# Gated cross-attention over heads with top-1 routed expert feed-forward layers

A Trainium2 kernel in raw Bass, and a series of changes to it. Each change is traced through the code, then its result is given.

The kernel works on pairs of 128-token tiles. Each compute engine runs its own program over the same sequence of slots, and slot k prepares pair k + 1, attends for pair k, finishes the output of pair k - 1 and routes pair k - 2. The tensor queue projects, transposes and multiplies into the PSUM buffers `pr`, `qg`, `tr` and `so`; the vector, scalar and Pool queues move, normalise and exponentiate, and Pool scatters the rows to DRAM by indirect DMA. A second loop fetches routed rows in blocks and applies the chosen expert to each. Nothing is scheduled automatically: counting semaphores such as `k_done`, `score_done`, `om_done` and `routed` carry the order between queues.

## The inputs

The reference program's inputs, by name, type and shape:

~~~text
x: float32 [8, 512, 256]
ctx_1024: float32 [8, 512, 256]
g_xattn: float32 [1]
g_ffn: float32 [1]
L0_xattn_Wq: float32 [256, 256]
L0_xattn_Wk: float32 [256, 256]
L0_xattn_Wv: float32 [256, 256]
L0_xattn_Wo: float32 [256, 256]
L0_ffn_Wg: float32 [256, 8]
L0_ffn_bg: float32 [8]
L0_ffn_W1: float32 [8, 256, 256]
L0_ffn_b1: float32 [8, 256]
L0_ffn_W2: float32 [8, 256, 256]
L0_ffn_b2: float32 [8, 256]
~~~

## The kernel

This version passes the check below. Parts that the changes do not touch are left out, as marked.

~~~python
from contextlib import ExitStack
import concourse.bass as bass
from concourse import mybir
ALU = mybir.AluOpType
ACT = mybir.ActivationFunctionType
AX = mybir.AxisListType
F32 = mybir.dt.float32
BF16 = mybir.dt.bfloat16
I32 = mybir.dt.int32
U32 = mybir.dt.uint32
P = 128
D = 256
KC = D // P
H = 16
EPS = 1e-5
GB = 4
T8 = 8
T_DVE = 2
E = 8
DE = D + E
RING = 8
ROW = D + 4
C_ID, C_TRI, C_MASK, C_REV, C_BASE, C_TRI8 = 0, P, 2 * P, 2 * P + 8, 2 * P + 16, 2 * P + 24
C_TOK = C_TRI8 + 64
C_NUM = C_TOK + 32
C_BLK = C_NUM + E * 32
C_END = C_BLK + 4
def wait(eng, sem, value):
    if isinstance(value, int) and value <= 0:
        return
    eng.wait_ge(sem, value)
def wait_apart(eng, sem, value, passed):
    if isinstance(value, int) and value <= 0:
        return
    eng.wait_ge(sem, value)
    eng.sem_inc(passed, 1)
class Steps:
    def __init__(self, eng, sem, call, per_call):
        self.eng, self.sem, self.base, self.per, self.at = eng, sem, call * per_call, per_call, 0
    def then(self, ins, passed=None):
        ins.then_inc(self.sem, 1)
        self.at += 1
        assert self.at <= self.per
        if passed is None:
            self.eng.wait_ge(self.sem, self.base + self.at)
        else:
            wait_apart(self.eng, self.sem, self.base + self.at, passed)
def flamingo_block(nc, x, x_t, ctx_t, g_x, g_f, w_kv, w_qg, w_o, wo_t, bg, w1b, w2, b2, consts, out):
    tokens = x.shape[0]
    tiles = tokens // P
    pairs = tiles // 2
    region = P + tokens
    blocks = tiles + E - 1
    x_v = x.rearrange("(p j) d -> p j d", p=P)
    rows = nc.dram_tensor("routed_rows", (E * region, ROW), F32).ap()
    with ExitStack() as stack:
        def sb(name, shape, dt=F32):
            return stack.enter_context(nc.sbuf_tensor("sb_" + name, shape, dt))
        def ps(name, shape):
            return stack.enter_context(nc.psum_tensor("ps_" + name, shape, F32))
        def sem(name):
            return stack.enter_context(nc.semaphore(name))
# ... lines 63 to 81 left out
        ve = sb("ve", [P, 2])
        rstd = sb("rstd", [P, 2])
        xt = sb("xt", [P, KC, 2, P])
        q_n = sb("q_n", [P, 2, D])
        xg = sb("xg", [P, pairs, 2, E])
        y_q = sb("y_q", [P, 32, H])
        y_k = sb("y_k", [P, 32, H])
        y_v = sb("y_v", [P, 32, H])
        qt = sb("qt", [P, 32, H])
        kt = sb("kt", [P, 32, H])
        vt = sb("vt", [P, 32, H])
        kb = sb("kb", [P, 32, T8, H])
        vb = sb("vb", [P, 32, T8, H])
        mx = sb("mx", [P, 2, 32])
        pe_x = sb("pe_x", [P, 2, 512])
        sm = sb("sm", [P, 2, 32])
        rs = sb("rs", [P, 2, 32])
        rt = sb("rt", [P, 2, 32])
        at = sb("at", [P, 2, GB, 4, H])
        om = sb("om", [P, 2, H, 32])
        cn = sb("cn", [P, 2, H, H])
        ot = sb("ot", [P, KC, 2, P])
        xs = sb("xs", [P, 2, ROW])
        st1 = sb("st1", [P, 2, 6])
        ve1 = sb("ve1", [P, 2])
        lg = sb("lg", [P, 2, E])
        lm = sb("lm", [P, 2])
        le = sb("le", [P, 2, E])
        lw = sb("lw", [P, 2])
        oh = sb("oh", [P, 2, E])
        oh_b = sb("oh_b", [P, 2, E], BF16)
        base = sb("base", [P, E])
        rb = sb("rb", [P, 2, E])
        tot = sb("tot", [P, 2, E])
        pos = sb("pos", [P, 2])
        pos_i = sb("pos_i", [P, 2], U32)
        pad_row = sb("pad_row", [P, ROW])
        nbm = sb("nbm", [P, E, 32])
        nb = sb("nb", [P, E])
        cmm = sb("cmm", [P, E, E])
        cum = sb("cum", [P, 2, E])
        org = sb("org", [P, E])
        fin = sb("fin", [P, E])
        past = sb("past", [P, 2, E])
        mine = sb("mine", [P, 2, E])
# ... lines 127 to 134 left out
        w1_sb = [sb(f"w1_{i}", [P, KC * D + KC]) for i in range(RING)]
        xb = [sb(f"xb_{i}", [P, ROW]) for i in range(RING)]
        xbn = [sb(f"xbn_{i}", [P, D]) for i in range(2)]
        xbt = [sb(f"xbt_{i}", [P, KC, P]) for i in range(2)]
# ... lines 139 to 162 left out
        at_done, at_out = sem("at_done"), sem("at_out")
        sum_done, inv_done, rt_done = sem("sum_done"), sem("inv_done"), sem("rt_done")
        av_done = sem("av_done")
        om_done = sem("om_done")
        cn_done, ot_done, ot_out, wo_done = sem("cn_done"), sem("ot_done"), sem("ot_out"), sem("wo_done")
        res_step, res_var, res_pow = sem("res_step"), sem("res_var"), sem("res_pow")
        pick_step, oh_done, rank_done = sem("pick_step"), sem("oh_done"), sem("rank_done")
        pos_step, rank_read, pos_done = sem("pos_step"), sem("rank_read"), sem("pos_done")
        routed = sem("routed")
        pad_in = sem("pad_in")
        tab_step, tab_done = sem("tab_step"), sem("tab_done")
        lap_done, lap_spread = sem("lap_done"), sem("lap_spread")
        xb_in = [sem(f"xb_in{i}") for i in range(RING)]
        w1_in = [sem(f"w1_in{i}") for i in range(RING)]
        xbn_done, xbt_done, xbt_out = sem("xbn_done"), sem("xbt_done"), sem("xbt_out")
        h_done, gelu_done = sem("h_done"), sem("gelu_done")
        y_done, yb_done, yf_done = sem("y_done"), sem("yb_done"), sem("yf_done")
        stored = [sem(f"stored{i}") for i in range(2)]
        ident = cst[:, C_ID:C_ID + P]
        block = stack.enter_context(nc.Block())
        def slots(eng, pre, slot):
            pre()
            slot(0)
            slot(1)
            with eng.Fori(2, pairs - 1) as k:
                slot(k)
            slot(pairs - 1)
            slot(pairs)
            slot(pairs + 1)
        def has(k, shift):
            return not isinstance(k, int) or 0 <= k + shift < pairs
        def block_slots(eng, slot, skew):
            for b in range(RING):
                slot(b, b, 0)
            with eng.Fori(1, blocks // RING) as turn:
                for q in range(RING):
                    slot(RING * turn + q, q, turn)
            for b in range(blocks - blocks % RING, blocks + skew):
                slot(b, b % RING, b // RING)
        def fetch_w1(eng, b, q):
            ex = eng.value_load(tab[0:1, 1, bass.ds(b, 1)], min_val=0, max_val=E - 1)
            wait(eng, gelu_done, b - RING + 1)
            eng.dma_start(w1_sb[q][:], w1b[bass.ds(ex, 1)].rearrange("a p f -> p (a f)")).then_inc(w1_in[q], 16)
        @block.sync
        def _(sp):
            def load_x(n):
                sp.wait_ge(x_in, 16 * n)
                sp.dma_start(x_sb[:, bass.ds(2 * n, 2), :], x_v[:, bass.ds(2 * n, 2), :]).then_inc(x_in, 16)
            def load(n):
                if has(n, 1):
                    load_x(n + 1)
                sp.wait_ge(v_done, n)
                sp.dma_start(ct[:].rearrange("p a b c -> p (a b c)"),
                             ctx_t[bass.ds(n, 1)].rearrange("a p f -> p (a f)")).then_inc(ct_in, 16)
                sp.wait_ge(q_done, n)
                sp.dma_start(xt[:].rearrange("p a b c -> p (a b c)"),
                             x_t[bass.ds(n, 1)].rearrange("a p f -> p (a f)")).then_inc(xt_in, 16)
# ... lines 220 to 235 left out
            sp.dma_start(rows.rearrange("(e r) w -> r e w", e=E)[0:P],
                         pad_row[:].unsqueeze(1).broadcast_to([P, E, ROW])).then_inc(pad_in, 16)
            sp.dma_start(w2_sb[:], w2).then_inc(late_in, 16)
            sp.dma_start(b2_sb[:].rearrange("p e d -> p (e d)"), b2.partition_broadcast(P)).then_inc(late_in, 16)
            with sp.Fori(3, pairs - 1) as n:
                load(n)
            load(pairs - 1)
            sp.wait_ge(tab_done, 1)
            sp.wait_ge(routed, 32 * pairs)
            sp.wait_ge(pad_in, 16)
            def fetch(b, q, turn):
                row = sp.value_load(tab[0:1, 0, bass.ds(b, 1)], min_val=0, max_val=(E - 1) * region + tokens)
                wait(sp, yf_done, b - RING + 1)
                sp.dma_start(xb[q][:], rows[bass.ds(row, P), :]).then_inc(xb_in[q], 16)
                if not isinstance(b, int) or b >= RING:
                    fetch_w1(sp, b, q)
            block_slots(sp, fetch, 0)
# ... lines 253 to 255 left out
        def _(pe):
            def project(src, w, dst, width, done):
                for s in range(2):
                    for kc in range(KC):
                        last = pe.matmul(dst[:, s * 512:s * 512 + width] if width > D else dst[:, s * D:(s + 1) * D],
                                         lhsT=src[:, kc, s, :], rhs=w[:, kc, :],
                                         start=(kc == 0), stop=(kc == KC - 1))
                last.then_inc(done, 1)
            def pr_read(n, out_sem):
                if isinstance(n, int) and n < 3:
                    wait(pe, out_sem, n)
                else:
                    pe.wait_ge(res_step, 3 * (n - 3) + 1)
            def project_k(n):
                pe.wait_ge(ct_in, 16 * (n + 1))
                pr_read(n, yk_out)
                project(ct, wkv[:, 0], pr[:, 512:1024], D, k_done)
            def project_v(n):
                pr_read(n, yv_out)
                project(ct, wkv[:, 1], pr[:, 0:512], D, v_done)
            def project_q(n):
                pe.wait_ge(xt_in, 16 * (n + 1))
                wait(pe, qn_done, n)
                wait(pe, yq_out, n)
                wait(pe, rank_read, n - 2)
                project(xt, wqg_c, qg, DE, q_done)
            def transpose_y(y, bank, done):
                for g in range(GB):
                    last = pe.transpose(tr[bank][:, g * P:(g + 1) * P],
                                        y[:, T8 * g:T8 * (g + 1), :].rearrange("p t h -> p (t h)"), ident)
                last.then_inc(done, 1)
            def transpose_k(n):
                pe.wait_ge(yk_out, n + 1)
                wait(pe, qt_out, n)
                transpose_y(y_k, 0, kt_done)
            def transpose_v(n):
                pe.wait_ge(yv_out, n + 1)
                wait(pe, vt_out, n)
                wait(pe, ot_out, n - 1)
                transpose_y(y_v, 1, vt_done)
            def transpose_q(n):
                pe.wait_ge(yq_out, n + 1)
                pe.wait_ge(kt_out, n + 1)
                wait(pe, at_out, 2 * n - 1)
                transpose_y(y_q, 0, qt_done)
            def scores(n):
                pe.wait_ge(qt_out, n + 1)
                pe.wait_ge(kb_done, 2 * n + 2)
                if isinstance(n, int) and n == 0:
                    pe.wait_ge(zero_ok, 1)
                for s in range(2):
                    wait(pe, om_done, 2 * n - 1 + s if not isinstance(n, int) or n > 0 else 0)
                    for g in range(GB):
                        for c in range(4):
                            i = (g * 4 + c) * 2 + s
                            q = s * 512 + g * P
                            last = pe.matmul(so[32 * c:32 * c + H, q:q + P], lhsT=qt[:, i, :],
                                             rhs=kb[:, i, :, :].rearrange("p t j -> p (t j)"),
                                             start=True, stop=True)
                    last.then_inc(score_done, 1)
            def transpose_a(n, more):
                for s in range(2):
                    pe.wait_ge(exp_done, 2 * n + s + 1)
                    if more:
                        pe.wait_ge((kt_out, vt_out)[s], n + 2)
                    elif s == 1:
                        pe.wait_ge(ot_out, n)
                    for g in range(GB):
                        last = pe.transpose(tr[s][:, g * P:(g + 1) * P],
                                            pe_x[:, s, g * P:(g + 1) * P], ident)
                    last.then_inc(at_done, 1)
            def values(n, s):
                pe.wait_ge(vb_done, n + 1)
                pe.wait_ge(at_out, 2 * n + s + 1)
# ... lines 330 to 334 left out
                                         rhs=vb[:, i, :, :].rearrange("p t h -> p (t h)"),
                                         start=True, stop=True)
                last.then_inc(av_done, 1)
            def transpose_o(n):
                pe.wait_ge(cn_done, n + 1)
                for kc in range(KC):
                    for s in range(2):
                        q = (kc * 2 + s) * P
                        last = pe.transpose(tr[1][:, q:q + P],
                                            cn[:, s, 8 * kc:8 * kc + 8, :].rearrange("p h i -> p (h i)"), ident)
                last.then_inc(ot_done, 1)
            def project_o(n, more):
                pe.wait_ge(ot_out, n + 1)
                if more:
                    pe.wait_ge(yv_out, n + 3)
                    pe.wait_ge(yk_out, n + 3)
                project(ot, wog, pr, DE, wo_done)
            def ranks(n):
                pe.wait_ge(oh_done, n + 1)
                rhs = oh_b[:].rearrange("p s e -> p (s e)")
                pe.matmul(rank_ps[:, 0:2 * E], lhsT=tri[:], rhs=rhs, start=True, stop=True)
                pe.matmul(rank_ps[:, 2 * E:4 * E], lhsT=ones[:], rhs=rhs, start=True, stop=True).then_inc(rank_done, 1)
            def slot(k):
                more = has(k, 1)
                first = isinstance(k, int) and k == 0
                if isinstance(k, int) and k == 1:
                    pe.wait_ge(consts_ok, 1)
                if more and not first:
                    project_k(k + 1)
                if has(k, 0):
                    scores(k)
                if has(k, -1):
                    transpose_o(k - 1)
                if has(k, -2):
                    ranks(k - 2)
                if isinstance(k, int) and k == 0:
                    pe.wait_ge(wog_ok, 1)
                if more:
                    project_v(k + 1)
                    transpose_k(k + 1)
                    project_q(k + 1)
                    transpose_v(k + 1)
                if has(k, -1):
                    project_o(k - 1, more)
                if has(k, 0):
                    transpose_a(k, more)
                if more:
                    transpose_q(k + 1)
                if has(k, 0):
                    values(k, 0)
                    values(k, 1)
            def pre():
                pe.wait_ge(wk_in, 16)
                project_k(0)
                pe.wait_ge(wq_in, 16)
                pe.wait_ge(zero_ok, 1)
                for kc in range(KC):
                    last = pe.matmul(qg[:, 0:DE], lhsT=mean_w[:], rhs=wqg[:, kc, :], start=(kc == 0), stop=(kc == KC - 1))
                last.then_inc(mean_done, 1)
                pe.wait_ge(wv_in, 16)
                project_v(0)
                pe.wait_ge(cst_in, 16)
                transpose_k(0)
                pe.wait_ge(wqg_ok, 1)
                project_q(0)
                transpose_v(0)
                pe.wait_ge(wo_in, 32)
                for hc in range(KC):
                    for kc in range(KC):
                        last = pe.matmul(pr[:, hc * E:(hc + 1) * E], lhsT=wo_sb[:, kc, hc * P:(hc + 1) * P],
                                         rhs=wqg_c[:, kc, D:DE], start=(kc == 0), stop=(kc == KC - 1))
                last.then_inc(wog_done, 1)
                project_k(1)
                transpose_q(0)
            slots(pe, pre, slot)
            def transpose_b(b, i):
                pe.wait_ge(xbn_done, b + 1)
                wait(pe, xbt_out, b - 1)
                for kc in range(KC):
                    last = pe.transpose(tr[i][:, kc * P:(kc + 1) * P], xbn[i][:, kc * P:(kc + 1) * P], ident)
                last.then_inc(xbt_done, 1)
            def layer1(b, q, turn):
                i = q % 2
                pe.wait_ge(xbt_out, b + 1)
                pe.wait_ge(w1_in[q], 16 * (turn + 1))
                wait(pe, gelu_done, b - 1)
                for ic in range(KC):
# ... lines 422 to 441 left out
            transpose_b(1, 1)
            def expert_slot(b, q, turn):
                i = q % 2
                known = isinstance(b, int)
                if not known or b < blocks:
                    layer1(b, q, turn)
                if not known or b > 0:
                    layer2(b - 1, 1 - i)
                if not known or b + 2 < blocks:
                    transpose_b(b + 2, i)
            block_slots(pe, expert_slot, 1)
        @block.scalar
        def _(act):
            def scale_q(n):
                act.wait_ge(q_done, n + 1)
                act.wait_ge(ln_pow, n + 1)
                wait(act, yq_out, n)
                for s in range(2):
                    last = act.activation(q_n[:, s, :], qg[:, 512 * s:512 * s + D], ACT.Copy, scale=rstd[:, s:s + 1])
                last.then_inc(qn_done, 1)
            def copy_qt(n):
                act.wait_ge(qt_done, n + 1)
                wait(act, score_done, 2 * n)
                act.copy(qt[:].rearrange("p a b -> p (a b)"), tr[0][:]).then_inc(qt_out, 1)
            def copy_kt(n):
                act.wait_ge(kt_done, n + 1)
                wait(act, kb_done, 2 * n)
                act.copy(kt[:].rearrange("p a b -> p (a b)"), tr[0][:]).then_inc(kt_out, 1)
            def copy_vt(n):
                act.wait_ge(vt_done, n + 1)
                wait(act, vb_done, n)
                act.copy(vt[:].rearrange("p a b -> p (a b)"), tr[1][:]).then_inc(vt_out, 1)
            def spread(dst, src, first, end):
                for t in range(first, end):
                    last = act.activation(dst[:, :, t, :], src[:], ACT.Copy, scale=cst[:, C_MASK + t:C_MASK + t + 1])
                return last
            def spread_k(n, first, end):
                if first == T_DVE:
                    wait(act, score_done, 2 * n)
                    act.wait_ge(kt_out, n + 1)
                last = spread(kb, kt, first, end)
                if end == T8:
                    last.then_inc(kb_done, 1)
            def spread_v(n):
                wait(act, av_done, 2 * n)
                act.wait_ge(vt_out, n + 1)
                spread(vb, vt, 0, T8).then_inc(vb_done, 1)
            def exps(n, s):
                act.wait_ge(sub_done, 2 * n + s + 1)
                act.activation(pe_x[:, s, :], pe_x[:, s, :], ACT.Exp, scale=float(H) ** -0.5).then_inc(exp_done, 1)
            def copy_at(n, s):
                act.wait_ge(at_done, 2 * n + s + 1)
                wait(act, av_done, 2 * n)
                act.copy(at[:, s].rearrange("p g c i -> p (g c) i"),
                         tr[s][:].rearrange("p (q w) -> p q w", w=32)[:, :, 0:H]).then_inc(at_out, 1)
            def copy_ot(n):
                act.wait_ge(ot_done, n + 1)
                wait(act, wo_done, n)
                act.copy(ot[:].rearrange("p a b c -> p (a b c)"), tr[1][:]).then_inc(ot_out, 1)
            def slot(k):
                more = has(k, 1)
                if has(k, 0):
                    spread_v(k)
                    exps(k, 0)
                if has(k, -1):
                    copy_ot(k - 1)
                if has(k, 0):
                    exps(k, 1)
                if more:
                    copy_kt(k + 1)
                    spread_k(k + 1, T_DVE, 4)
                    scale_q(k + 1)
                    copy_vt(k + 1)
                    spread_k(k + 1, 4, 5)
                if has(k, 0):
                    copy_at(k, 0)
                    copy_at(k, 1)
                if more:
                    spread_k(k + 1, 5, 6)
                    copy_qt(k + 1)
                    spread_k(k + 1, 6, T8)
            def pre():
                copy_kt(0)
                spread_k(0, T_DVE, 5)
                scale_q(0)
                spread_k(0, 5, T8)
                copy_vt(0)
                copy_qt(0)
                act.wait_ge(gate_in, 48)
                act.activation(tg[:], gates[:], ACT.Tanh).then_inc(tanh_ok, 1)
            slots(act, pre, slot)
            def expert_slot(b, q, turn):
                i = q % 2
                known = isinstance(b, int)
                if not known or b < blocks:
                    act.wait_ge(h_done, b + 1)
                    wait(act, y_done, b - 1)
# ... lines 539 to 541 left out
                    last.then_inc(gelu_done, 1)
                if not known or b + 2 < blocks:
                    copy_xbt(b + 2, i)
                if known and b + 3 < RING:
                    fetch_w1(act, b + 3, b + 3)
            def copy_xbt(b, i):
                act.wait_ge(xbt_done, b + 1)
                wait(act, h_done, b - 1)
                act.copy(xbt[i][:].rearrange("p a b -> p (a b)"), tr[i][:, 0:KC * P]).then_inc(xbt_out, 1)
# ... lines 551 to 557 left out
        def _(dve):
            def stats_x_1(n):
                dve.wait_ge(x_in, 16 * (n + 1))
                for s in range(2):
                    last = dve.bn_stats(st[:, s, :], x_sb[:, bass.ds(2 * n + s, 1), :].rearrange("p a d -> p (a d)"))
                last.then_inc(ln_step, 1)
            def stats_x_2(n):
                wait_apart(dve, ln_step, 2 * n + 1, passed_dve)
                for s in range(2):
                    last = dve.bn_aggr(mv[:, s, :], st[:, s, :])
                last.then_inc(ln_step, 1)
            def stats_x_3(n):
                dve.wait_ge(ln_step, 2 * n + 2)
                wait(dve, ln_pow, n)
                dve.tensor_scalar(ve[:], mv[:, :, 1], EPS, None, ALU.add).then_inc(ln_var, 1)
            def turn_k(n):
                dve.wait_ge(k_done, n + 1)
                wait(dve, kt_done, n)
                dve.transpose(y_k[:].rearrange("p t h -> p h t"),
                              pr[:, 512:1024].rearrange("p (s h i) -> p h s i", s=2, h=H)).then_inc(yk_out, 1)
            def turn_v(n):
                dve.wait_ge(v_done, n + 1)
                wait(dve, vt_done, n)
                dve.transpose(y_v[:].rearrange("p t j -> p j t"),
                              pr[:, 0:512].rearrange("p (s h j) -> p j s h", s=2, h=H)).then_inc(yv_out, 1)
            def turn_q(n):
                dve.wait_ge(qn_done, n + 1)
                dve.tensor_copy(xg[:, bass.ds(n, 1)].rearrange("p a s e -> p (a s) e"),
                                qg[:].rearrange("p (s c) -> p s c", s=2)[:, :, D:DE])
                wait(dve, qt_done, n)
                dve.transpose(y_q[:].rearrange("p t h -> p h t"),
                              q_n[:].rearrange("p s (h i) -> p h s i", h=H)).then_inc(yq_out, 1)
            def spread_k(n):
                dve.wait_ge(kt_out, n + 1)
                wait(dve, score_done, 2 * n)
                for t in range(T_DVE):
                    last = dve.tensor_scalar(kb[:, :, t, :], kt[:], cst[:, C_MASK + t:C_MASK + t + 1], None, ALU.mult)
                last.then_inc(kb_done, 1)
            def scores_of(s):
                return so[:, 512 * s:512 * (s + 1)].rearrange("p (t j) -> p t j", j=H)
            def largest(n, s):
                dve.wait_ge(score_done, 2 * n + s + 1)
                dve.tensor_reduce(mx[:, s, :], scores_of(s), AX.X, ALU.max).then_inc(max_done, 1)
            def shift(n, s):
                wait(dve, at_done, 2 * n)
                dve.wait_ge(max_done, 2 * n + s + 1)
                dve.tensor_tensor(pe_x[:, s, :].rearrange("p (t j) -> p t j", j=H), scores_of(s),
                                  mx[:, s, :].unsqueeze(2).broadcast_to([P, 32, H]), ALU.subtract).then_inc(sub_done, 1)
            def sums(n, s):
                dve.wait_ge(exp_done, 2 * n + s + 1)
                dve.tensor_reduce(sm[:, s, :], pe_x[:, s, :].rearrange("p (t j) -> p t j", j=H), AX.X, ALU.add).then_inc(sum_done, 1)
            def invert(n):
                dve.wait_ge(sum_done, 2 * n + 2)
                wait(dve, rt_done, n)
                dve.reciprocal(rs[:], sm[:]).then_inc(inv_done, 1)
            def turn_inverse(n):
                dve.wait_ge(inv_done, n + 1)
                wait(dve, cn_done, n)
                dve.transpose(rt[:].rearrange("p s t -> p (s t)"), rs[:].rearrange("p s t -> p (s t)")).then_inc(rt_done, 1)
            def turn_o(n, s):
                wait(dve, cn_done, n)
                dve.wait_ge(av_done, 2 * n + s + 1)
                dve.transpose(om[:, s], so[:, 512 * s:512 * (s + 1)].rearrange("p (t h) -> p h t", h=H)).then_inc(om_done, 1)
            def residual(n):
                step = Steps(dve, res_step, n, 3)
                dve.wait_ge(wo_done, n + 1)
                wait(dve, routed, 32 * n)
                pr_s = pr[:].rearrange("p (s c) -> p s c", s=2)
                dve.scalar_tensor_tensor(xs[:, :, 0:D], pr_s[:, :, 0:D], tg[:, 0:1],
                                         x_sb[:, bass.ds(2 * n, 2), :], ALU.mult, ALU.add)
                step.then(dve.scalar_tensor_tensor(lg[:], pr_s[:, :, D:DE], tg[:, 0:1],
                                                   xg[:, bass.ds(n, 1)].rearrange("p a s e -> p (a s) e"), ALU.mult, ALU.add))
                for s in range(2):
                    last = dve.bn_stats(st1[:, s, :], xs[:, s, 0:D])
                step.then(last, passed_dve)
                for s in range(2):
                    last = dve.bn_aggr(xs[:, s, D:D + 2], st1[:, s, :])
                step.then(last)
                dve.tensor_scalar(ve1[:], xs[:, :, D + 1], EPS, None, ALU.add).then_inc(res_var, 1)
                dve.tensor_copy(xs[:, :, D + 2], cst[:, bass.ds(C_TOK + 2 * n, 2)])
            def wide(ap):
                return ap.unsqueeze(1).broadcast_to([P, 2, E])
            def deep(ap):
                return ap.unsqueeze(2).broadcast_to([P, 2, E])
            def pick_1(n):
                dve.wait_ge(res_pow, n + 1)
                for s in range(2):
                    last = dve.scalar_tensor_tensor(lg[:, s, :], lg[:, s, :], xs[:, s, D + 1:D + 2],
                                                    bg_sb[:], ALU.mult, ALU.add)
                last.then_inc(pick_step, 1)
            def pick_2(n):
                dve.wait_ge(pick_step, 4 * n + 1)
                dve.tensor_reduce(lm[:], lg[:], AX.X, ALU.max).then_inc(pick_step, 1)
            def pick_3(n):
                dve.wait_ge(pick_step, 4 * n + 2)
                for s in range(2):
                    last = dve.scalar_tensor_tensor(le[:, s, :], lg[:, s, :], lm[:, s:s + 1], cst[:, C_REV:C_REV + E],
                                                    ALU.is_equal, ALU.mult)
                last.then_inc(pick_step, 1)
            def pick_4(n):
                dve.wait_ge(pick_step, 4 * n + 3)
                dve.tensor_reduce(lw[:], le[:], AX.X, ALU.max).then_inc(pick_step, 1)
            def pick_5(n):
                dve.wait_ge(pick_step, 4 * n + 4)
                wait(dve, rank_done, n)
                dve.tensor_tensor(oh[:], le[:], deep(lw[:]), ALU.is_equal)
                dve.tensor_tensor(oh_b[:], le[:], deep(lw[:]), ALU.is_equal).then_inc(oh_done, 1)
            def read_ranks(n):
                dve.wait_ge(rank_done, n + 1)
                dve.tensor_copy(tot[:].rearrange("p s e -> p (s e)"), rank_ps[:, 2 * E:4 * E])
                dve.tensor_tensor(rb[:], rank_ps[:, 0:2 * E].rearrange("p (s e) -> p s e", s=2), wide(base[:]),
                                  ALU.add).then_inc(rank_read, 1)
            def place_1(n):
                dve.wait_ge(rank_read, n + 1)
                dve.tensor_tensor(rb[:, 1, :], rb[:, 1, :], tot[:, 0, :], ALU.add)
                dve.tensor_tensor(base[:], base[:], tot[:, 0, :], ALU.add).then_inc(pos_step, 1)
            def place_2(n):
                dve.wait_ge(pos_step, 3 * n + 1)
                dve.tensor_tensor(rb[:], rb[:], oh[:], ALU.mult)
                dve.tensor_tensor(base[:], base[:], tot[:, 1, :], ALU.add).then_inc(pos_step, 1)
            def place_3(n):
                dve.wait_ge(pos_step, 3 * n + 2)
                dve.tensor_reduce(pos[:], rb[:], AX.X, ALU.add).then_inc(pos_step, 1)
            def place_4(n):
                dve.wait_ge(pos_step, 3 * n + 3)
                dve.tensor_copy(pos_i[:], pos[:]).then_inc(pos_done, 1)
            def slot(k):
                if has(k, 1):
                    stats_x_1(k + 1)
                if has(k, -2):
                    pick_4(k - 2)
                if has(k, 0):
                    largest(k, 0)
                if has(k, -2):
                    pick_5(k - 2)
                if has(k, 1):
                    stats_x_2(k + 1)
                if has(k, 0):
                    shift(k, 0)
                    largest(k, 1)
                if has(k, 1):
                    stats_x_3(k + 1)
                    turn_k(k + 1)
                if has(k, 0):
                    shift(k, 1)
                if has(k, -2):
                    read_ranks(k - 2)
                    place_1(k - 2)
                    place_2(k - 2)
                if has(k, 0):
                    sums(k, 0)
                if has(k, -2):
                    place_3(k - 2)
                if has(k, 1):
                    turn_v(k + 1)
                if has(k, -2):
                    place_4(k - 2)
                if has(k, 0):
                    sums(k, 1)
                    invert(k)
                if has(k, 1):
                    turn_q(k + 1)
                if has(k, 0):
                    turn_inverse(k)
                if has(k, 1):
                    spread_k(k + 1)
                if has(k, -1):
                    residual(k - 1)
                if has(k, 0):
                    turn_o(k, 0)
                if has(k, -1):
                    pick_1(k - 1)
                if has(k, 0):
                    turn_o(k, 1)
                if has(k, -1):
                    pick_2(k - 1)
                    pick_3(k - 1)
            def pre():
                step = Steps(dve, setup_step, 0, 3)
                dve.memset(neg_half[:], -0.5)
                dve.memset(ones[:], 1.0)
                dve.memset(mean_w[:], 1.0 / D)
                dve.memset(xs[:], 0.0)
                dve.memset(tab_f[:], 0.0)
                dve.memset(pad_row[:], 0.0)
                step.then(dve.memset(so[:], 0.0))
                dve.memset(pad_row[:, D + 2:D + 3], 2.0 * tokens)
                dve.sem_inc(zero_ok, 1)
                turn_k(0)
                dve.wait_ge(wq_in, 16)
                dve.wait_ge(mean_done, 1)
                dve.tensor_tensor(wqg_c[:], wqg[:], qg[:, 0:DE].unsqueeze(1).broadcast_to([P, KC, DE]),
                                  ALU.subtract).then_inc(wqg_ok, 1)
                stats_x_1(0)
                stats_x_2(0)
                stats_x_3(0)
                turn_v(0)
                dve.wait_ge(cst_in, 16)
                spread_k(0)
                turn_q(0)
                dve.tensor_copy(tri[:], cst[:, C_TRI:C_TRI + P])
                step.then(dve.tensor_copy(base[:], cst[:, C_BASE:C_BASE + E]))
                dve.sem_inc(consts_ok, 1)
                dve.wait_ge(wo_in, 32)
                dve.wait_ge(wog_done, 1)
                dve.tensor_copy(wog[:, :, D:DE], pr[:, 0:KC * E].rearrange("p (c e) -> p c e", c=KC)).then_inc(wog_ok, 1)
                dve.wait_ge(gate_in, 48)
                dve.wait_ge(tanh_ok, 1)
            slots(dve, pre, slot)
            step = Steps(dve, tab_step, 0, 15)
            step.then(dve.tensor_tensor(nbm[:], base[:].unsqueeze(2).broadcast_to([P, E, 32]),
# ... lines 769 to 775 left out
            def block_number(half, times_p):
                at_c = C_BLK + 2 * half + times_p
                return cst[:, at_c:at_c + 1]
# ... lines 779 to 804 left out
            step.then(dve.tensor_scalar(skip[:], qg[:, 0:64], block_number(0, 0), 2.0 * tokens, ALU.is_gt, ALU.mult))
            def norm_b(b, q, turn):
                i = q % 2
                dve.wait_ge(xb_in[q], 16 * (turn + 1))
                wait(dve, xbt_done, b - 1)
                dve.tensor_scalar(xbn[i][:], xb[q][:, 0:D], xb[q][:, D:D + 1], xb[q][:, D + 1:D + 2],
                                  ALU.subtract, ALU.mult).then_inc(xbn_done, 1)
            def finish(b, q, nth):
                i = q % 2
                ex = dve.value_load(tab[0:1, 1, bass.ds(b, 1)], min_val=0, max_val=E - 1)
                dve.wait_ge(y_done, b + 1)
                wait(dve, stored[i], 16 * nth)
                dve.tensor_tensor(yo[i][:], so[:, 512 * i:512 * i + D],
                                  b2_sb[:, bass.ds(ex, 1), :].rearrange("p a d -> p (a d)"), ALU.add).then_inc(yb_done, 1)
                dve.tensor_tensor(tok_i[i][:], xb[q][:, D + 2:D + 3], skip[:, bass.ds(b, 1)], ALU.add)
                dve.wait_ge(yb_done, b + 1)
                dve.scalar_tensor_tensor(yf[i][:], yo[i][:], tg[:, 1:2], xb[q][:, 0:D], ALU.mult, ALU.add).then_inc(yf_done, 1)
            dve.wait_ge(late_in, 32)
            for b in range(3):
                norm_b(b, b, 0)
            def expert_slot(b, q, turn):
                known = isinstance(b, int)
                if not known or b + 3 < blocks:
                    norm_b(b + 3, (q + 3) % RING, turn + (q + 3) // RING)
                if not known or b > 0:
                    finish(b - 1, (q - 1) % RING, RING // 2 * turn + (q - 1) // 2)
            block_slots(dve, expert_slot, 1)
        @block.gpsimd
        def _(pool):
            def pow_x(n):
                pool.wait_ge(ln_var, n + 1)
                wait(pool, qn_done, n)
                pool.tensor_tensor(rstd[:], ve[:], neg_half[:], ALU.pow).then_inc(ln_pow, 1)
            def pow_x1(n):
                pool.wait_ge(res_var, n + 1)
                pool.tensor_tensor(xs[:, :, D + 1], ve1[:], neg_half[:], ALU.pow).then_inc(res_pow, 1)
            def divide(n):
                pool.wait_ge(rt_done, n + 1)
                pool.wait_ge(om_done, 2 * n + 2)
                wait(pool, ot_done, n)
                for s in range(2):
                    last = pool.tensor_tensor(cn[:, s], om[:, s, :, 0:H],
                                              rt[:, s, 0:H].unsqueeze(1).broadcast_to([P, H, H]), ALU.mult)
                last.then_inc(cn_done, 1)
            def route(n):
                pool.wait_ge(pos_done, n + 1)
                wait_apart(pool, res_pow, n + 1, passed_pool)
                for s in range(2):
                    pool.indirect_dma_start(rows, bass.IndirectOffsetOnAxis(ap=pos_i[:, s:s + 1], axis=0),
                                            xs[:, s, :], None).then_inc(routed, 16)
            def slot(k):
                if has(k, -1):
                    divide(k - 1)
                if has(k, 1):
                    pow_x(k + 1)
                if has(k, -2):
                    route(k - 2)
                if has(k, -1):
                    pow_x1(k - 1)
            def pre():
                pool.wait_ge(zero_ok, 1)
                pow_x(0)
            slots(pool, pre, slot)
            def store(b, q, turn):
                i = q % 2
                wait_apart(pool, yf_done, b + 1, passed_pool)
                pool.indirect_dma_start(out, bass.IndirectOffsetOnAxis(ap=tok_i[i][:, 0:1], axis=0),
                                        yf[i][:], None, bounds_check=tokens - 1, oob_is_err=False).then_inc(stored[i], 16)
            block_slots(pool, store, 0)
def kernel(x, ctx_1024, g_xattn, g_ffn, L0_xattn_Wq, L0_xattn_Wk, L0_xattn_Wv, L0_xattn_Wo, L0_ffn_Wg,
           L0_ffn_bg, L0_ffn_W1, L0_ffn_b1, L0_ffn_W2, L0_ffn_b2):
    import concourse.bacc as bacc
    import numpy as np
    from concourse.bass_utils import run_bass_kernel_spmd
    a = {k: np.asarray(v) for k, v in locals().items() if k in (
        "x", "ctx_1024", "g_xattn", "g_ffn", "L0_xattn_Wq", "L0_xattn_Wk", "L0_xattn_Wv", "L0_xattn_Wo",
        "L0_ffn_Wg", "L0_ffn_bg", "L0_ffn_W1", "L0_ffn_b1", "L0_ffn_W2", "L0_ffn_b2")}
    shape = a["x"].shape
    tokens = shape[0] * shape[1]
    tiles = tokens // P
    pairs = tiles // 2
    region = P + tokens
    def chunked(w):
        return np.moveaxis(w.reshape(w.shape[:-2] + (KC, P, w.shape[-1])), -3, -2)
    ctx_t = a["ctx_1024"].reshape(P, pairs, 2, KC, P).transpose(1, 4, 3, 2, 0).reshape(pairs, P, KC * 2 * P)
    x_t = a["x"].reshape(P, pairs, 2, KC, P).transpose(1, 4, 3, 2, 0).reshape(pairs, P, KC * 2 * P)
    w_kv = np.stack([chunked(a[f"L0_xattn_W{n}"].T) for n in "kv"], axis=1)
    w_qg = chunked(np.concatenate([a["L0_xattn_Wq"].T, a["L0_ffn_Wg"]], axis=1))
# ... lines 893 to 915 left out
    aps = [nc.dram_tensor(k, v.shape, mybir.dt.from_np(v.dtype), kind="ExternalInput").ap() for k, v in ins.items()]
    out = nc.dram_tensor("out_rows", (tokens, D), F32, kind="ExternalOutput").ap()
# ... lines 918 to 921 left out
~~~

## The check

Each version is built for the chip and then run in the instruction-level simulator with its race detector on. The run must end, and the outputs must be finite and agree with the reference within bounds. A version can fail by a data race (a PSUM bank conflict among them), a semaphore race, a deadlock, NaN or inf, wrong values, a read of memory that it has not written, or a refusal by the build. The simulator fills memory that was never written with NaN and refuses most reads of bytes that still belong to an earlier tile.

## Change 1, to the kernel above

~~~diff
--- before.py
+++ after.py
@@ -303,8 +303,8 @@
                 pe.wait_ge(kb_done, 2 * n + 2)
                 if isinstance(n, int) and n == 0:
                     pe.wait_ge(zero_ok, 1)
-                for s in range(2):
-                    wait(pe, om_done, 2 * n - 1 + s if not isinstance(n, int) or n > 0 else 0)
+                wait(pe, om_done, 2 * n)
+                for s in range(2):
                     for g in range(GB):
                         for c in range(4):
                             i = (g * 4 + c) * 2 + s
@@ -356,10 +356,9 @@
                 pe.matmul(rank_ps[:, 2 * E:4 * E], lhsT=ones[:], rhs=rhs, start=True, stop=True).then_inc(rank_done, 1)
             def slot(k):
                 more = has(k, 1)
-                first = isinstance(k, int) and k == 0
                 if isinstance(k, int) and k == 1:
                     pe.wait_ge(consts_ok, 1)
-                if more and not first:
+                if more:
                     project_k(k + 1)
                 if has(k, 0):
                     scores(k)
~~~

The change makes `scores` wait once for `om_done` at `2 * n` before both halves, and lets slot 0 issue `project_k(1)`, which `pre` also issues. Two things are to be checked: whether `turn_k(n)` reads `pr[:, 512:1024]` only after the last `project_k(n)` has written it, whatever `k_done` counts, and whether `om_done` can reach `2 * n` before `scores(n)` issues any matmul.

`pre` issues `project_k(0)` and `project_k(1)`, and slot 0 issues `project_k(1)` again, so `k_done` is 3 before `project_k(2)` starts and the wait in `turn_k(2)` no longer names its own projection. In vector slot k, however, `turn_k(k + 1)` follows `largest(k, 1)`, which waits for `score_done` at 2k + 2. The tensor queue issues `project_k(k + 1)` before `scores(k)`, and the Trainium skill's TensorE page states that matmuls complete in program order, so that wait covers the projection. The repeat in slot 0 reads the right `ct`: `load(2)` refills it only at `v_done` 2, raised by the later `project_v(1)`.

Each `turn_o` adds one to `om_done`, so 2n comes with `turn_o(n - 1, 1)` in vector slot n - 1. It waits for `av_done` at 2n, from `values(n - 1, 1)`, the last call of tensor slot n - 1, and for `cn_done` at n - 1, from `divide(n - 2)`. Ahead of it, `turn_q(n)` and `residual(n - 2)` rest on `project_q(n)` and `project_o(n - 2)`, also of tensor slot n - 1. Nothing from tensor slot n is needed.

Verdict: it passes the check.

Result: the version passed the check.

## Change 2, on top of change 1

~~~diff
--- before.py
+++ after.py
@@ -303,8 +303,8 @@
                 pe.wait_ge(kb_done, 2 * n + 2)
                 if isinstance(n, int) and n == 0:
                     pe.wait_ge(zero_ok, 1)
-                wait(pe, om_done, 2 * n)
-                for s in range(2):
+                for s in range(2):
+                    wait(pe, om_done, 2 * n - 1 + s if not isinstance(n, int) or n > 0 else 0)
                     for g in range(GB):
                         for c in range(4):
                             i = (g * 4 + c) * 2 + s
@@ -362,10 +362,10 @@
                     project_k(k + 1)
                 if has(k, 0):
                     scores(k)
+                if has(k, -2):
+                    ranks(k - 2)
                 if has(k, -1):
                     transpose_o(k - 1)
-                if has(k, -2):
-                    ranks(k - 2)
                 if isinstance(k, int) and k == 0:
                     pe.wait_ge(wog_ok, 1)
                 if more:
~~~

The change returns the `om_done` wait in `scores` to one per half and issues `ranks(k - 2)` before `transpose_o(k - 1)`. Two things are to be checked: whether each half of `so` has been read by its `turn_o(n - 1, s)` before `scores(n)` overwrites it, and whether `pick_5(k - 2)` can raise `oh_done` without anything that follows `ranks(k - 2)` on the tensor queue.

`scores(n)` writes half s at columns `s * 512 + g * P` of `so`, and `turn_o(n - 1, s)` reads `so[:, 512 * s:512 * (s + 1)]`. Each `turn_o` adds one to `om_done`, half 0 before half 1 on the vector queue. The count 2n - 1 + s equals 2(n - 1) + s + 1, which is reached exactly when `turn_o(n - 1, s)` completes. The matmuls of half 0 never touch the columns that `turn_o(n - 1, 1)` may still be reading. For n = 0 the value is 0 and `zero_ok` orders the memset instead.

`ranks(k - 2)` waits for `oh_done` at k - 1, raised by `pick_5(k - 2)` in vector slot k. Ahead of it stand `stats_x_1(k + 1)`, `pick_4(k - 2)` and `largest(k, 0)`. The last needs `score_done` at 2k + 1, from `scores(k)`, issued before `ranks(k - 2)`. `pick_4(k - 2)` needs `pick_3(k - 2)` of vector slot k - 1. `pick_5(k - 2)` itself needs `rank_done` at k - 2, from `ranks(k - 3)` in tensor slot k - 1. None of them uses `transpose_o(k - 1)` or its `ot_done`, so the moved wait closes no circle.

Verdict: it passes the check.

Result: the version passed the check.

## Change 3, to the kernel above

~~~diff
--- before.py
+++ after.py
@@ -101,7 +101,7 @@
         om = sb("om", [P, 2, H, 32])
         cn = sb("cn", [P, 2, H, H])
         ot = sb("ot", [P, KC, 2, P])
-        xs = sb("xs", [P, 2, ROW])
+        xs = [sb(f"xs_{i}", [P, 2, ROW]) for i in range(2)]
         st1 = sb("st1", [P, 2, 6])
         ve1 = sb("ve1", [P, 2])
         lg = sb("lg", [P, 2, E])
@@ -182,13 +182,13 @@
         block = stack.enter_context(nc.Block())
         def slots(eng, pre, slot):
             pre()
-            slot(0)
-            slot(1)
-            with eng.Fori(2, pairs - 1) as k:
-                slot(k)
-            slot(pairs - 1)
-            slot(pairs)
-            slot(pairs + 1)
+            slot(0, 0)
+            slot(1, 1)
+            with eng.Fori(1, pairs // 2 - 1) as turn:
+                slot(2 * turn, 0)
+                slot(2 * turn + 1, 1)
+            for k in range(pairs - 2, pairs + 2):
+                slot(k, k % 2)
         def has(k, shift):
             return not isinstance(k, int) or 0 <= k + shift < pairs
         def block_slots(eng, slot, skew):
@@ -354,7 +354,7 @@
                 rhs = oh_b[:].rearrange("p s e -> p (s e)")
                 pe.matmul(rank_ps[:, 0:2 * E], lhsT=tri[:], rhs=rhs, start=True, stop=True)
                 pe.matmul(rank_ps[:, 2 * E:4 * E], lhsT=ones[:], rhs=rhs, start=True, stop=True).then_inc(rank_done, 1)
-            def slot(k):
+            def slot(k, q):
                 more = has(k, 1)
                 first = isinstance(k, int) and k == 0
                 if isinstance(k, int) and k == 1:
@@ -498,7 +498,7 @@
                 act.wait_ge(ot_done, n + 1)
                 wait(act, wo_done, n)
                 act.copy(ot[:].rearrange("p a b c -> p (a b c)"), tr[1][:]).then_inc(ot_out, 1)
-            def slot(k):
+            def slot(k, q):
                 more = has(k, 1)
                 if has(k, 0):
                     spread_v(k)
@@ -618,10 +618,10 @@
                 wait(dve, cn_done, n)
                 dve.wait_ge(av_done, 2 * n + s + 1)
                 dve.transpose(om[:, s], so[:, 512 * s:512 * (s + 1)].rearrange("p (t h) -> p h t", h=H)).then_inc(om_done, 1)
-            def residual(n):
+            def residual(n, xs):
                 step = Steps(dve, res_step, n, 3)
                 dve.wait_ge(wo_done, n + 1)
-                wait(dve, routed, 32 * n)
+                wait(dve, routed, 32 * n - 32)
                 pr_s = pr[:].rearrange("p (s c) -> p s c", s=2)
                 dve.scalar_tensor_tensor(xs[:, :, 0:D], pr_s[:, :, 0:D], tg[:, 0:1],
                                          x_sb[:, bass.ds(2 * n, 2), :], ALU.mult, ALU.add)
@@ -639,7 +639,7 @@
                 return ap.unsqueeze(1).broadcast_to([P, 2, E])
             def deep(ap):
                 return ap.unsqueeze(2).broadcast_to([P, 2, E])
-            def pick_1(n):
+            def pick_1(n, xs):
                 dve.wait_ge(res_pow, n + 1)
                 for s in range(2):
                     last = dve.scalar_tensor_tensor(lg[:, s, :], lg[:, s, :], xs[:, s, D + 1:D + 2],
@@ -681,7 +681,7 @@
             def place_4(n):
                 dve.wait_ge(pos_step, 3 * n + 3)
                 dve.tensor_copy(pos_i[:], pos[:]).then_inc(pos_done, 1)
-            def slot(k):
+            def slot(k, q):
                 if has(k, 1):
                     stats_x_1(k + 1)
                 if has(k, -2):
@@ -722,11 +722,11 @@
                 if has(k, 1):
                     spread_k(k + 1)
                 if has(k, -1):
-                    residual(k - 1)
+                    residual(k - 1, xs[1 - q])
                 if has(k, 0):
                     turn_o(k, 0)
                 if has(k, -1):
-                    pick_1(k - 1)
+                    pick_1(k - 1, xs[1 - q])
                 if has(k, 0):
                     turn_o(k, 1)
                 if has(k, -1):
@@ -737,7 +737,8 @@
                 dve.memset(neg_half[:], -0.5)
                 dve.memset(ones[:], 1.0)
                 dve.memset(mean_w[:], 1.0 / D)
-                dve.memset(xs[:], 0.0)
+                for i in range(2):
+                    dve.memset(xs[i][:], 0.0)
                 dve.memset(tab_f[:], 0.0)
                 dve.memset(pad_row[:], 0.0)
                 step.then(dve.memset(so[:], 0.0))
@@ -835,7 +836,7 @@
                 pool.wait_ge(ln_var, n + 1)
                 wait(pool, qn_done, n)
                 pool.tensor_tensor(rstd[:], ve[:], neg_half[:], ALU.pow).then_inc(ln_pow, 1)
-            def pow_x1(n):
+            def pow_x1(n, xs):
                 pool.wait_ge(res_var, n + 1)
                 pool.tensor_tensor(xs[:, :, D + 1], ve1[:], neg_half[:], ALU.pow).then_inc(res_pow, 1)
             def divide(n):
@@ -846,21 +847,21 @@
                     last = pool.tensor_tensor(cn[:, s], om[:, s, :, 0:H],
                                               rt[:, s, 0:H].unsqueeze(1).broadcast_to([P, H, H]), ALU.mult)
                 last.then_inc(cn_done, 1)
-            def route(n):
+            def route(n, xs):
                 pool.wait_ge(pos_done, n + 1)
                 wait_apart(pool, res_pow, n + 1, passed_pool)
                 for s in range(2):
                     pool.indirect_dma_start(rows, bass.IndirectOffsetOnAxis(ap=pos_i[:, s:s + 1], axis=0),
                                             xs[:, s, :], None).then_inc(routed, 16)
-            def slot(k):
+            def slot(k, q):
                 if has(k, -1):
                     divide(k - 1)
                 if has(k, 1):
                     pow_x(k + 1)
                 if has(k, -2):
-                    route(k - 2)
+                    route(k - 2, xs[q])
                 if has(k, -1):
-                    pow_x1(k - 1)
+                    pow_x1(k - 1, xs[1 - q])
             def pre():
                 pool.wait_ge(zero_ok, 1)
                 pow_x(0)
~~~

The change gives `xs` two buffers chosen by slot parity, unrolls the slot loop by two, and lowers the `routed` wait in `residual` by one pair. Two things are to be checked: whether `residual`, `pow_x1`, `pick_1` and `route` use the same `xs` buffer for a given pair, and whether `route(n - 1)` has finished reading `pos_i` before `place_4(n)` overwrites it.

In slot k, `residual`, `pick_1` and `pow_x1` take pair k - 1 with `xs[1 - q]`, and `route` takes pair k - 2 with `xs[q]`. The calls `slot(2 * turn, 0)`, `slot(2 * turn + 1, 1)` and `slot(k, k % 2)` keep q equal to the parity of k, so pair n always uses buffer n mod 2. This place holds.

`pos_i` is still one buffer. `route(0)` in Pool slot 2 starts two indirect DMAs that read it, each adding 16 to `routed`. `place_4(1)` in vector slot 3 waits only for `pos_step` at 6. The last `routed` wait ahead of it is that of `residual(1)` in slot 2, now 32 - 32 = 0. `pick_1(1)` waits for `res_pow` at 2, which shows only that `route(0)` was issued; the Trainium skill's DMA page makes the completion semaphore the ordering. So `place_4(1)` can overwrite indices still being read.

`residual(2)` is weak too: `route(1)` may be in flight and fill its count of 32. It follows `place_4(1)` in slot 3, so `pos_i` is met first.

Verdict: it fails with a data race.

Result: the version failed with a data race.

~~~text
RaceCondition: Single-core race (core 0)
WRITE(sb_pos_i) without proper synchronization with prior op READ(sb_pos_i) that updates routed to 16, but this WRITE only waited on routed >= 0.
Prior Instruction I-4687 :  PL DMACopy out=[dt.float32@routed_rows_set:[[260, 33792], [1, 260]]] in=[dt.float32@sb_xs_0_set:[[520, 128], [1, 260]], dt.uint32@sb_pos_i_set:[[2, 128], [1, 1]], R[Pool_last_index_4685]] queue=qPoolDynamic mode=Copy oob_is_err=True cce_op=AluOpType.bypass single_packet=False ant_dge_precooked=False  update:S[routed]+=16
Current Instruction I-3607 : DVE TensorCopy wait:S[pos_step]>=R[DVE_tmp_3504] out=[dt.uint32@sb_pos_i_set:[[2, 128], [1, 2]]] in=[dt.float32@sb_pos_set:[[2, 128], [1, 2]]]  update:S[pos_done]++1
~~~

## Change 4, to the kernel above

~~~diff
--- before.py
+++ after.py
@@ -101,7 +101,7 @@
         om = sb("om", [P, 2, H, 32])
         cn = sb("cn", [P, 2, H, H])
         ot = sb("ot", [P, KC, 2, P])
-        xs = sb("xs", [P, 2, ROW])
+        xs = [sb(f"xs_{i}", [P, 2, ROW]) for i in range(2)]
         st1 = sb("st1", [P, 2, 6])
         ve1 = sb("ve1", [P, 2])
         lg = sb("lg", [P, 2, E])
@@ -182,13 +182,13 @@
         block = stack.enter_context(nc.Block())
         def slots(eng, pre, slot):
             pre()
-            slot(0)
-            slot(1)
-            with eng.Fori(2, pairs - 1) as k:
-                slot(k)
-            slot(pairs - 1)
-            slot(pairs)
-            slot(pairs + 1)
+            slot(0, 0)
+            slot(1, 1)
+            with eng.Fori(1, pairs // 2 - 1) as turn:
+                slot(2 * turn, 0)
+                slot(2 * turn + 1, 1)
+            for k in range(pairs - 2, pairs + 2):
+                slot(k, k % 2)
         def has(k, shift):
             return not isinstance(k, int) or 0 <= k + shift < pairs
         def block_slots(eng, slot, skew):
@@ -354,7 +354,7 @@
                 rhs = oh_b[:].rearrange("p s e -> p (s e)")
                 pe.matmul(rank_ps[:, 0:2 * E], lhsT=tri[:], rhs=rhs, start=True, stop=True)
                 pe.matmul(rank_ps[:, 2 * E:4 * E], lhsT=ones[:], rhs=rhs, start=True, stop=True).then_inc(rank_done, 1)
-            def slot(k):
+            def slot(k, q):
                 more = has(k, 1)
                 first = isinstance(k, int) and k == 0
                 if isinstance(k, int) and k == 1:
@@ -498,7 +498,7 @@
                 act.wait_ge(ot_done, n + 1)
                 wait(act, wo_done, n)
                 act.copy(ot[:].rearrange("p a b c -> p (a b c)"), tr[1][:]).then_inc(ot_out, 1)
-            def slot(k):
+            def slot(k, q):
                 more = has(k, 1)
                 if has(k, 0):
                     spread_v(k)
@@ -618,10 +618,10 @@
                 wait(dve, cn_done, n)
                 dve.wait_ge(av_done, 2 * n + s + 1)
                 dve.transpose(om[:, s], so[:, 512 * s:512 * (s + 1)].rearrange("p (t h) -> p h t", h=H)).then_inc(om_done, 1)
-            def residual(n):
+            def residual(n, xs):
                 step = Steps(dve, res_step, n, 3)
                 dve.wait_ge(wo_done, n + 1)
-                wait(dve, routed, 32 * n)
+                wait(dve, routed, 32 * n - 32)
                 pr_s = pr[:].rearrange("p (s c) -> p s c", s=2)
                 dve.scalar_tensor_tensor(xs[:, :, 0:D], pr_s[:, :, 0:D], tg[:, 0:1],
                                          x_sb[:, bass.ds(2 * n, 2), :], ALU.mult, ALU.add)
@@ -639,7 +639,7 @@
                 return ap.unsqueeze(1).broadcast_to([P, 2, E])
             def deep(ap):
                 return ap.unsqueeze(2).broadcast_to([P, 2, E])
-            def pick_1(n):
+            def pick_1(n, xs):
                 dve.wait_ge(res_pow, n + 1)
                 for s in range(2):
                     last = dve.scalar_tensor_tensor(lg[:, s, :], lg[:, s, :], xs[:, s, D + 1:D + 2],
@@ -680,8 +680,9 @@
                 dve.tensor_reduce(pos[:], rb[:], AX.X, ALU.add).then_inc(pos_step, 1)
             def place_4(n):
                 dve.wait_ge(pos_step, 3 * n + 3)
+                wait(dve, routed, 32 * n)
                 dve.tensor_copy(pos_i[:], pos[:]).then_inc(pos_done, 1)
-            def slot(k):
+            def slot(k, q):
                 if has(k, 1):
                     stats_x_1(k + 1)
                 if has(k, -2):
@@ -722,11 +723,11 @@
                 if has(k, 1):
                     spread_k(k + 1)
                 if has(k, -1):
-                    residual(k - 1)
+                    residual(k - 1, xs[1 - q])
                 if has(k, 0):
                     turn_o(k, 0)
                 if has(k, -1):
-                    pick_1(k - 1)
+                    pick_1(k - 1, xs[1 - q])
                 if has(k, 0):
                     turn_o(k, 1)
                 if has(k, -1):
@@ -737,7 +738,8 @@
                 dve.memset(neg_half[:], -0.5)
                 dve.memset(ones[:], 1.0)
                 dve.memset(mean_w[:], 1.0 / D)
-                dve.memset(xs[:], 0.0)
+                for i in range(2):
+                    dve.memset(xs[i][:], 0.0)
                 dve.memset(tab_f[:], 0.0)
                 dve.memset(pad_row[:], 0.0)
                 step.then(dve.memset(so[:], 0.0))
@@ -835,7 +837,7 @@
                 pool.wait_ge(ln_var, n + 1)
                 wait(pool, qn_done, n)
                 pool.tensor_tensor(rstd[:], ve[:], neg_half[:], ALU.pow).then_inc(ln_pow, 1)
-            def pow_x1(n):
+            def pow_x1(n, xs):
                 pool.wait_ge(res_var, n + 1)
                 pool.tensor_tensor(xs[:, :, D + 1], ve1[:], neg_half[:], ALU.pow).then_inc(res_pow, 1)
             def divide(n):
@@ -846,21 +848,21 @@
                     last = pool.tensor_tensor(cn[:, s], om[:, s, :, 0:H],
                                               rt[:, s, 0:H].unsqueeze(1).broadcast_to([P, H, H]), ALU.mult)
                 last.then_inc(cn_done, 1)
-            def route(n):
+            def route(n, xs):
                 pool.wait_ge(pos_done, n + 1)
                 wait_apart(pool, res_pow, n + 1, passed_pool)
                 for s in range(2):
                     pool.indirect_dma_start(rows, bass.IndirectOffsetOnAxis(ap=pos_i[:, s:s + 1], axis=0),
                                             xs[:, s, :], None).then_inc(routed, 16)
-            def slot(k):
+            def slot(k, q):
                 if has(k, -1):
                     divide(k - 1)
                 if has(k, 1):
                     pow_x(k + 1)
                 if has(k, -2):
-                    route(k - 2)
+                    route(k - 2, xs[q])
                 if has(k, -1):
-                    pow_x1(k - 1)
+                    pow_x1(k - 1, xs[1 - q])
             def pre():
                 pool.wait_ge(zero_ok, 1)
                 pow_x(0)
~~~

The change gives `xs` two parity-chosen buffers, unrolls the slot loop by two, lowers the `routed` wait in `residual` by one pair, and adds a `routed` wait to `place_4`. Two things are to be checked: whether `routed` can reach `32 * n` without anything that follows `place_4(n)` on the vector queue, and whether `route(n - 2)` has finished reading its `xs` buffer before `residual(n)` rewrites it.

Each `route` issues two DMAs of 16, so 32n on `routed` means routes 0 to n - 1. `place_4(n)` sits in vector slot n + 2, and `route(n - 1)` in Pool slot n + 1. That route waits for `pos_done` at n, from `place_4(n - 1)` in vector slot n + 1, and for `res_pow` at n, from `pow_x1(n - 1)` in Pool slot n. Ahead of it, `divide(n)` needs `turn_inverse(n)` and `turn_o(n, 1)` of vector slot n, and `pow_x(n + 2)` needs `stats_x_3(n + 2)` of vector slot n + 1. Everything asked of the vector queue precedes `place_4(n)`.

`residual(n)` and `route(n - 2)` share buffer n mod 2, and the wait `32 * n - 32` counts routes 0 to n - 2. The Trainium skill's DMA page warns that a later DMA on the same semaphore can fill an earlier one's count. Here `route(n - 1)` needs `place_4(n - 1)`, which itself waits for `routed` at 32(n - 1). No later increment exists before then, so `route(n - 2)` has finished before `residual(n)` writes.

Verdict: it passes the check.

Result: the version passed the check.
